# A change to a kernel

A Trainium2 kernel in Tile. Each change is traced through the code before it is run; then its result is given, and at the end why.

## The inputs

From the reference program:

~~~python
kernel_name = 'mk_decoder_preln_d2_seqx_r4_07c152'
~~~

The reference program's inputs, by name, type and shape:

~~~text
x: float32 [8, 512, 256]
ctx_1024: float32 [8, 512, 256]
mask_Bx1xSxS2_ik1: int32 [8, 1, 512, 512]
mask_BxS2_bk0: bool [8, 512]
L0_attn_Wq: float32 [256, 256]
L0_attn_Wk: float32 [256, 256]
L0_attn_Wv: float32 [256, 256]
L0_attn_gamma: float32 [1]
L0_xattn_adj: float32 [512, 512]
L0_xattn_Wq: float32 [256, 256]
L0_xattn_bq: float32 [256]
L0_xattn_Wk: float32 [256, 256]
L0_xattn_bk: float32 [256]
L0_xattn_Wv: float32 [256, 256]
L0_xattn_bv: float32 [256]
L0_xattn_Wo: float32 [256, 256]
L0_xattn_bo: float32 [256]
L0_ffn_wqkv: float32 [2, 256, 1536]
L0_ffn_q_scale: float32 [2, 64]
L0_ffn_k_scale: float32 [2, 64]
L0_ffn_wo: float32 [2, 512, 256]
L0_ffn_ln_g: float32 [2, 256]
L0_ffn_ln_b: float32 [2, 256]
L0_ffn_w1: float32 [2, 256, 1364]
L0_ffn_b1: float32 [2, 1364]
L0_ffn_w2: float32 [2, 682, 256]
L0_ffn_b2: float32 [2, 256]
L1_attn_wq: float32 [256, 256]
L1_attn_bq: float32 [256]
L1_attn_wk: float32 [256, 256]
L1_attn_bk: float32 [256]
L1_attn_wv: float32 [256, 256]
L1_attn_bv: float32 [256]
L1_attn_wo: float32 [256, 256]
L1_attn_bo: float32 [256]
L1_xattn_ln_gamma: float32 [256]
L1_xattn_ln_beta: float32 [256]
L1_xattn_Wq: float32 [256, 512]
L1_xattn_Wkv: float32 [256, 1024]
L1_xattn_Wout: float32 [512, 256]
L1_ffn_router_w: float32 [256, 8]
L1_ffn_w1: float32 [8, 256, 1024]
L1_ffn_w2: float32 [8, 1024, 256]
~~~

## The kernel

This version passes the check below. Parts that the changes do not touch are left out, as marked.

~~~python
import heapq
import itertools
from contextlib import ExitStack, contextmanager, nullcontext
import numpy as np
import concourse.bass as bass
import concourse.tile as tile
from concourse import bass_isa, mybir
from concourse.masks import make_identity
F32 = mybir.dt.float32
F32R = mybir.dt.float32r
BF16 = mybir.dt.bfloat16
I32 = mybir.dt.int32
# ... lines 13 to 18 left out
DRAM = bass.MemoryType.DRAM
P = 128
B, S, C = 8, 512, 256
NST = S // P
NT = B * NST
# ... lines 24 to 34 left out
class Decoder:
    def __init__(self, ctx, tc, t):
        self.tc, self.nc, self.t = tc, tc.nc, t
        nc = self.nc
        self.const = ctx.enter_context(tc.tile_pool(name="const", bufs=1))
        self.wpool = ctx.enter_context(tc.tile_pool(name="weights", bufs=2))
        self.psum = None
        self.dram = ctx.enter_context(tc.tile_pool(name="dram", bufs=1, space=DRAM))
# ... lines 43 to 55 left out
    def alloc(self, pool, shape, dtype, tag, bufs=None):
        self.n_names += 1
        return pool.tile(shape, dtype, tag=tag, name=f"{tag}_{self.n_names}", bufs=bufs)
    @contextmanager
    def banks(self, name="psum", bufs=2):
        with self.tc.tile_pool(name=name, bufs=bufs, space=PSUM, reuse_waits="tile") as self.psum:
# ... lines 62 to 79 left out
        ps = self.bank(tag)
# ... lines 81 to 118 left out
    def transposed_rows(self, pool, rows, tag, bufs=2):
# ... lines 120 to 186 left out
        ps = self.transpose4([o[:, i * P : (i + 1) * P] for i in range(n // P)], "pj")
# ... lines 188 to 194 left out
    def stage_self_attention(self, w):
        nc = self.nc
        wq, wk, wv = w
        with self.tc.tile_pool(name="sa", bufs=2) as pool:
# ... lines 199 to 201 left out
            for b in range(B):
                xn = self.alloc(pool, [P, NST, C], F32, "sa_xn")
# ... lines 204 to 258 left out
    def stage_cross_attention(self, w):
        nc, t = self.nc, self.t
        wq, wk, wv, wo = w
        with self.tc.tile_pool(name="xa", bufs=2) as pool:
# ... lines 263 to 271 left out
            for b in range(B):
# ... lines 273 to 276 left out
                mask = self.alloc(pool, [P, NST, S], I32, "xa_mask")
# ... lines 278 to 281 left out
                xn = self.alloc(pool, [P, NST, C], F32, "xa_xn", bufs=1)
# ... lines 283 to 358 left out
    def stage_local_transformer(self, w_attn, prefetch):
        nc, t = self.nc, self.t
        with self.tc.tile_pool(name="lt", bufs=1) as outer:
            y = self.alloc(outer, [P, NT, C], F32, "lt_y")
            with self.tc.tile_pool(name="lt0", bufs=1) as pool:
# ... lines 364 to 372 left out
    def local_attention(self, l, y, w):
        nc, t = self.nc, self.t
        wqkv, wo = w
        with self.tc.tile_pool(name="la", bufs=1) as pool:
            mask = self.alloc(pool, [P, 2 * P], F32, "la_mask")
# ... lines 378 to 484 left out
    def local_ffn(self, l, y, w, last):
        nc, t = self.nc, self.t
        w1, w2 = w
        with self.tc.tile_pool(name="lf", bufs=2, reuse_waits="tile") as pool:
# ... lines 489 to 591 left out
    def stage_quantized_attention(self, w):
        nc, t = self.nc, self.t
        with self.tc.tile_pool(name="qa", bufs=1) as pool:
# ... lines 595 to 603 left out
            with self.tc.tile_pool(name="qa1", bufs=2) as tmp:
# ... lines 605 to 675 left out
            with self.tc.tile_pool(name="qa2", bufs=2) as tmp:
# ... lines 677 to 688 left out
            with self.tc.tile_pool(name="qa3", bufs=1) as tmp:
# ... lines 690 to 698 left out
            with self.tc.tile_pool(name="qa4", bufs=2) as tmp:
# ... lines 700 to 711 left out
            with self.tc.tile_pool(name="qa5", bufs=2) as tmp:
# ... lines 713 to 750 left out
        ps = self.transpose4([xi[:, :P], xi[:, P:]])
# ... lines 752 to 850 left out
    def stage_media_attention(self, w, out):
        nc, t = self.nc, self.t
        wq, wkv, wo = w
        with self.tc.tile_pool(name="ma", bufs=2) as pool:
            gb = self.alloc(pool, [P, 4], F32, "ma_gb", bufs=1)
            nc.sync.dma_start(gb, t["e_ln"])
            xn = self.alloc(pool, [P, NT, C], F32, "ma_xn", bufs=1)
# ... lines 858 to 861 left out
            for b in range(B):
# ... lines 863 to 867 left out
                nc.sync.dma_start(keys, t["e_mask"][b : b + 1, :].broadcast_to([P, S]))
                bias = self.alloc(pool, [P, S], F32, "ma_bias")
                nc.vector.tensor_scalar(bias, keys, 0.0, BIG, ALU.is_equal, ALU.mult)
                for i in range(NST):
                    self.normalize(xn[:, b * NST + i, :], xn[:, b * NST + i, :], stats, b * NST + i)
                xnT = self.alloc(pool, [P, 2, S], F32, "ma_xnT")
                for c in range(2):
                    ps = self.transpose4([xn[:, b * NST + i, c * P : (c + 1) * P] for i in range(NST)])
# ... lines 876 to 905 left out
    def media_items(self, pool, b, i, qT, kT, v, bias, wo):
# ... lines 907 to 909 left out
        def item(h):
# ... lines 911 to 920 left out
            return dict(
                score=score, nk=S, bias=bias, sum=sums[:, h : h + 1],
# ... lines 923 to 936 left out
    def clear_slots(self):
        self.slots = self.alloc(self.dram, [2 * NEXP * CAP, C], F32, "slots")
        self.results = self.alloc(self.dram, [NEXP * CAP, C], F32, "results")
        with self.tc.tile_pool(name="zero", bufs=1) as pool:
# ... lines 941 to 946 left out
    def stage_moe(self, w, out):
        nc, t = self.nc, self.t
        with self.tc.tile_pool(name="moe", bufs=2) as pool:
# ... lines 950 to 952 left out
            with self.tc.tile_pool(name="route", bufs=2) as tmp:
# ... lines 954 to 969 left out
    def route(self, pool, slot_in, slot_out, weight):
        nc, t = self.nc, self.t
        def flat(tag):
            return self.alloc(pool, [P, NT], F32, tag, bufs=1)
# ... lines 974 to 978 left out
        xn = self.alloc(pool, [P, NT, C], F32, "moe_xn", bufs=1)
        logits = per_expert("moe_logits")
        for b in range(B):
            for i in range(NST):
                self.normalize(xn[:, b * NST + i, :], self.x[:, b * NST + i, :], stats, b * NST + i)
            xnT = self.transposed_rows(pool, xn[:, b * NST : (b + 1) * NST, :], "moe_xnT")
# ... lines 985 to 994 left out
        top, gate = flat("moe_top"), flat("moe_gate")
        nc.vector.tensor_reduce(top, logits, AX.X, ALU.max)
        top_bc = top.unsqueeze(2).broadcast_to([P, NT, NEXP])
        ex, hot = per_expert("moe_ex"), per_expert("moe_hot")
        nc.vector.tensor_tensor(ex, logits, top_bc, ALU.subtract)
        nc.scalar.activation(ex, ex, AF.Exp)
        nc.vector.tensor_reduce(gate, ex, AX.X, ALU.add)
# ... lines 1002 to 1006 left out
        which = flat("moe_which")
# ... lines 1008 to 1010 left out
        nc.vector.tensor_tensor(hot, e8, which.unsqueeze(2).broadcast_to([P, NT, NEXP]), ALU.is_equal)
# ... lines 1012 to 1026 left out
        step = 1
        while step < NT:
            nxt = self.alloc(pool, [P, NT, NEXP], F32, "moe_scan2")
            nc.vector.tensor_copy(nxt[:, :step, :], scan[:, :step, :])
            nc.vector.tensor_tensor(nxt[:, step:, :], scan[:, step:, :], scan[:, : NT - step, :], ALU.add)
            scan, step = nxt, step * 2
# ... lines 1033 to 1037 left out
        pos, keep, base = flat("moe_pos"), flat("moe_keep"), flat("moe_base")
        nc.vector.tensor_reduce(pos, place, AX.X, ALU.add)
        nc.vector.tensor_scalar(pos, pos, -1.0, None, ALU.add)
        nc.vector.tensor_scalar(keep, pos, float(CAP), None, ALU.is_lt)
        nc.vector.tensor_tensor(weight, gate, keep, ALU.mult)
# ... lines 1043 to 1046 left out
        spare = flat("moe_spare")
# ... lines 1048 to 1051 left out
        nc.vector.tensor_tensor(base, base, keep, ALU.mult)
        nc.vector.tensor_tensor(base, base, spare, ALU.add)
        nc.vector.tensor_copy(slot_in, base)
        for i in range(NT):
            nc.gpsimd.indirect_dma_start(
                self.slots, bass.IndirectOffsetOnAxis(ap=slot_in[:, i : i + 1], axis=0), xn[:, i, :], None
# ... lines 1058 to 1086 left out
class FastDecoder(Decoder):
# ... lines 1088 to 1092 left out
    AT_ONCE = 10**5
    NOWHERE = 8192.0
    def __init__(self, ctx, tc, t):
        super().__init__(ctx, tc, t)
        self.sums = self.alloc(self.dram, [self.N_SUMS, 4, S], F32, "sums")
        self.invs = self.alloc(self.dram, [self.N_SUMS, 4, S], F32, "invs")
# ... lines 1099 to 1107 left out
    def stage_self_attention(self, w, ahead):
        nc = self.nc
        wk, wq, wv = w
        self.ok = self.alloc(self.const, [P, 1], F32, "g_ok")
        nc.vector.memset(self.ok, 1.0)
        with self.tc.tile_pool(reuse_waits="tile", name="sa", bufs=2) as pool, self.tc.tile_pool(
            reuse_waits="tile", name="sps", bufs=2, space=PSUM
        ) as psum:
            gamma = self.alloc(pool, [P, 1], F32, "gamma", bufs=1)
            nc.sync.dma_start(gamma, self.t["a_gamma"].broadcast_to([P, 1]))
# ... lines 1118 to 1138 left out
            def norm(b):
# ... lines 1140 to 1142 left out
                d["xn"] = self.alloc(pool, [P, NST, C], F32, "sa_xn", bufs=3)
                for i in range(NST):
                    self.normalize(d["xn"][:, i, :], x[:, i, :], stats, i)
            def turn(b):
                d = held[b]
                d["xnT"] = self.alloc(pool, [P, 2, S], F32, "sa_xnT")
                for c in range(2):
                    ps = bank("pj")
                    for i in range(NST):
                        nc.tensor.transpose(
                            ps[:, i * P : (i + 1) * P], d["xn"][:, i, c * P : (c + 1) * P], self.ident
# ... lines 1154 to 1165 left out
            def project(b):
                d = held[b]
                d["u"] = self.alloc(pool, [P, 2, S], F32, "sa_u")
                for c in range(2):
                    ps = bank("pj")
                    for k in range(2):
                        nc.tensor.matmul(
                            ps, wu[:, k, c * P : (c + 1) * P], d["xnT"][:, k, :], start=(k == 0), stop=(k == 1)
                        )
                    self.evac(d["u"][:, c, :], ps)
# ... lines 1176 to 1186 left out
            def weigh(b):
                d = held[b]
                for j in range(NST):
# ... lines 1190 to 1200 left out
                    nc.vector.scalar_tensor_tensor(o, ps[:, :C], scale, d["xn"][:, j, :], ALU.mult, ALU.add)
# ... lines 1202 to 1208 left out
            self.x_ln = [self.alloc(self.const, [P, NT], F32, "x_ln_" + n) for n in ("mean", "rstd")]
# ... lines 1210 to 1213 left out
            project(0)
            values(0)
            for b in range(B):
                scores(b)
                if b + 1 < B:
                    turn(b + 1)
                    project(b + 1)
                    values(b + 1)
                weigh(b)
                if b + 2 < B:
# ... lines 1224 to 1230 stand in the diff
            ok = self.alloc(pool, [P, NT], F32, "sa_ok", bufs=1)
            nc.vector.tensor_scalar(ok, inv, 1.0 / self.SHIFTED_MAX, 1.0 / self.SHIFTED_MIN, ALU.max, ALU.min)
            nc.vector.tensor_tensor(ok, ok, inv, ALU.is_equal)
            least = self.alloc(pool, [P, 1], F32, "sa_least", bufs=1)
            nc.vector.tensor_reduce(least, ok, AX.X, ALU.min)
            nc.vector.tensor_tensor(self.ok, self.ok, least, ALU.min)
    def reserve(self, pool, *tiles):
        for tag, shape, bufs in tiles:
            self.alloc(pool, shape, F32, tag, bufs=bufs)
    def newest(self, engine):
        return next(i for i in reversed(self.nc.cur_bb.bb.instructions) if i.engine == engine)
    def in_turn(self):
        return self.tc.issue_after(self.newest(mybir.EngineType.PE))
    def together(self, n):
        yield 0
        last = next(i for i in reversed(self.nc.cur_bb.bb.instructions) if i.engine == mybir.EngineType.PE)
        with self.tc.issue_after(last), self.tc.high_priority(self.AT_ONCE):
            yield from range(1, n)
    def rsqrt(self, pool, out, v, tag):
        nc = self.nc
        t = self.alloc(pool, [P, v.shape[1]], F32, tag)
        nc.vector.tensor_scalar(out.bitcast(I32), v.bitcast(I32), -0.5, float(0x5F3759DF), ALU.mult, ALU.add)
# ... lines 1253 to 1256 left out
    def ln_pieces(self, pool, rows, out, tag):
# ... lines 1258 to 1267 left out
        def guess():
            nc.vector.tensor_copy(mean, mv[:, :, 0])
            nc.vector.tensor_scalar(var, mv[:, :, 1], EPS, None, ALU.add)
            nc.vector.tensor_scalar(
                rstd.bitcast(I32), var.bitcast(I32), -0.5, float(0x5F3759DF), ALU.mult, ALU.add
# ... lines 1273 to 1287 left out
    def clear_slots(self):
        self.slots = self.alloc(self.dram, [NEXP * CAP, self.WIDE], F32, "slots")
        self.sent = []
    def rows_done(self, b):
        self.due.append(b)
        while self.due and self.keep:
            self.keep(self.due.pop(0))
    def stage_cross_attention(self, ahead):
# ... lines 1296 to 1301 stand in the diff
        later = Background()
        early = ExitStack()
        first = early.enter_context(self.tc.tile_pool(reuse_waits="tile", name="xa0", bufs=2, side="right"))
        pool = first
        qsc = self.alloc(pool, [P, 2], F32, "x_qsc", bufs=1)
        qb = self.alloc(pool, [P, 4], F32, "x_qb", bufs=1)
# ... lines 1308 to 1315 left out
        yield
# ... lines 1317 to 1329 left out
        for e in range(2):
            nc.vector.tensor_tensor(
                qb[:, 2 * e : 2 * e + 2], bq, qsc[:, e : e + 1].broadcast_to([P, 2]), ALU.mult
# ... lines 1333 to 1335 left out
        ps = self.pj()
        for k in range(2):
            nc.tensor.matmul(ps[:1, :C], bv[:, k : k + 1], wo[:, k, :], start=(k == 0), stop=(k == 1))
        nc.vector.tensor_tensor(row, ps[:1, :C], bo, ALU.add)
        ps = self.pj()
        nc.tensor.matmul(ps[:, :C], self.ones[:1, :], row, start=True, stop=True)
# ... lines 1342 to 1367 stand in the diff
        def prepare(b):
            d = held[b] = {"v": v_pad[b % 2]}
            own = (first, second)[b % 2]
            def load():
                d["ctxT"] = self.alloc(first, [P, 2, S], F32, "x_ctxT")
# ... lines 1373 to 1387 stand in the diff
            def turn(c):
                ps = self.pj()
                for i in range(NST):
                    nc.tensor.transpose(
                        ps[:, i * P : (i + 1) * P], d["xn"][:, i, c * P : (c + 1) * P], self.ident
                    )
                nc.scalar.copy(d["xnT"][:, c, :], ps)
            def project(wt, src, g):
                ps = self.pj()
                for k in range(2):
                    nc.tensor.matmul(
                        ps, wt[:, k, g * P : (g + 1) * P], src[:, k, :], start=(k == 0), stop=(k == 1)
                    )
                return ps
            def queries(g):
                ps = project(wq, d["xnT"], g)
# ... lines 1404 to 1408 left out
            def keys(g):
                ps = project(wk, d["ctxT"], g)
# ... lines 1411 to 1418 left out
                nc.scalar.copy(
                    d["v"][:, i, :, 1:17], ps[:, :C].rearrange("p (h d) -> p h d", d=16)
                )
            K = [lambda g=g: keys(g) for g in range(2)]
            V = [lambda i=i: values(i) for i in range(NST)]
            T = [lambda c=c: turn(c) for c in range(2)]
# ... lines 1425 to 1431 stand in the diff
            yield [V[1]]
            yield [T[0]]
            yield [T[1], V[2]]
# ... lines 1435 to 1442 stand in the diff
                thunk()
            yield
        yield Ahead.MAIN
        with self.tc.tile_pool(reuse_waits="tile", name="xa", bufs=2) as pool, self.tc.tile_pool(
            reuse_waits="tile", name="xps", bufs=1, space=PSUM
        ) as psum:
# ... lines 1449 to 1453 left out
            def paced(thunk):
                with self.tc.issue_after(marks[-2]):
                    thunk()
            def scores(n):
                b, rest = divmod(n, 16)
                G, kt = divmod(rest, 4)
# ... lines 1460 to 1464 left out
                for m in self.together(4):
                    r = (m + 2) % 4
                    rows = slice(32 * r, 32 * r + 32)
                    nc.tensor.matmul(
                        pair[r // 2][:, r % 2, :], d["k"][rows, g, kt * P : (kt + 1) * P], d["q"][rows, e, g, :],
                        start=True, stop=True,
                    )
            def soften(n):
                b, rest = divmod(n, 16)
                kt = rest % 4
                d = held[b]
                for p in range(2):
                    ex = self.alloc(pool, [P, 2, 512], F32, "x_e", bufs=6)
                    nc.scalar.activation(ex, d["e"][rest][p], AF.Exp)
                    nc.vector.tensor_tensor(
                        ex, ex, d["share"][:, kt, :].unsqueeze(1).broadcast_to([P, 2, 512]), ALU.mult
                    )
                    d["e"][rest][p] = ex
                marks.append(self.newest(mybir.EngineType.DVE))
            def weigh(n):
                b, rest = divmod(n, 16)
                G, kt = divmod(rest, 4)
                g, e = divmod(G, 2)
                d = held[b]
                if kt == 0:
                    d["po"] = self.alloc(psum, [P, 512], F32, "po")
                ex = d["e"].pop(rest)
                for m in self.together(4):
                    r = (m + 2) % 4
                    nc.tensor.matmul(
                        d["po"][32 * r : 32 * r + 32, :], d["v"][:, kt, 8 * g + 2 * r + e, :],
                        ex[r // 2][:, r % 2, :], start=(kt == 0), stop=(kt == 3),
                    )
                if kt == 3:
# ... lines 1499 to 1512 left out
                    def divide(rows):
                        for r in range(4):
                            nc.sync.dma_start(wide[at[r], :], rows[r : r + 1, :].broadcast_to([16, S]))
# ... lines 1516 to 1540 left out
            for i in range(n + 2):
# ... lines 1542 to 1554 left out
                if i == 1:
                    ahead.step()
                if i == n - 14:
                    early.close()
                if i >= n - 12:
                    ahead.step(3)
            ahead.step(100)
# ... lines 1562 to 1566 left out
    def local_attention(self, l, y, ahead):
        nc, t = self.nc, self.t
        wqkv, wo = self.load_local_attention(l)
        yield
# ... lines 1571 to 1573 left out
        first = early.enter_context(self.tc.tile_pool(reuse_waits="tile", name="la0", bufs=2, side=sides[0]))
        tab = {}
        for n in ("cos", "sin"):
            tab[n] = self.alloc(first, [P, NST, 2, 64], F32, "la_" + n, bufs=1)
            nc.sync.dma_start(tab[n], t["c_rope_" + n].rearrange("(i p) j d -> p i j d", p=P))
        scale = self.alloc(first, [P, 2, 64], F32, "la_scale", bufs=1)
        for j, n in ((0, "c_qs"), (1, "c_ks")):
            nc.sync.dma_start(scale[:, j, :], t[n][l : l + 1, :].broadcast_to([P, 64]))
# ... lines 1582 to 1587 left out
        def turn(b, k):
            d = held.setdefault(b, {})
            if k == 0:
                d["hT"] = self.alloc(first, [P, 2, S], F32, "la_hT", bufs=1)
                d["v"] = self.alloc((first, second)[b % 2], [P, NST, S], F32, f"la_v{b % 2}", bufs=1)
                d["qkT"] = self.alloc((first, second)[b % 2], [P, 8, S], F32, f"la_qkT{b % 2}", bufs=1)
# ... lines 1594 to 1604 left out
        def project(b, i, j):
            d = held[b]
            if j == 0:
                d["rows", i] = self.alloc(first, [P, 2 * S], F32, "la_qk", bufs=4)
                d["sq"] = self.alloc(first, [P, 2 * S], F32, "la_sq")
            ps = self.pj()
            for k in range(2):
                nc.tensor.matmul(
                    ps, d["hT"][:, k, i * P : (i + 1) * P], wqkv[:, k, j * S : (j + 1) * S],
                    start=(k == 0), stop=(k == 1),
                )
            if j == 2:
                nc.scalar.copy(d["v"][:, i, :], ps)
            else:
                nc.scalar.activation(d["sq"][:, j * S : (j + 1) * S], ps, AF.Square)
                nc.scalar.copy(d["rows", i][:, j * S : (j + 1) * S], ps)
            if j == 1:
                d["sq", i] = d["sq"]
        def square(b, i):
            d = held[b]
            if i % 2 == 0:
                d["ss"] = self.alloc(first, [P, 2, 16], F32, "la_ss")
# ... lines 1627 to 1629 left out
        def root(b):
            d = held[b]
            d["rn"] = self.alloc(first, [P, 2, 16], F32, "la_rn")
            ss, rn = (x.rearrange("p i h -> p (i h)") for x in (d["ss"], d["rn"]))
            nc.vector.tensor_scalar(ss, ss, 1e-24, None, ALU.max)
            self.rsqrt(first, rn, ss, "la_rt")
        def rotate(b, i):
# ... lines 1637 to 1639 left out
            nc.vector.tensor_tensor(
                q3, q3, rn.unsqueeze(2).broadcast_to([P, 16, 64]), ALU.mult
            )
            q4 = qk.rearrange("p (j h d) -> p j h d", j=2, d=64)
            r = self.alloc(first, [P, 2 * S], F32, "la_r", bufs=1)
            r4 = r.rearrange("p (j h d) -> p j h d", j=2, d=64)
            cos = tab["cos"][:, i].unsqueeze(2).broadcast_to([P, 2, 8, 64])
            sin = tab["sin"][:, i].unsqueeze(2).broadcast_to([P, 2, 8, 64])
# ... lines 1648 to 1664 left out
        def prepare(b):
# ... lines 1666 to 1670 left out
            p, t, s, r = project, turn_heads, square, rotate
# ... lines 1672 to 1682 left out
        yield
        for thunks in prepare(0):
            for thunk in thunks:
                thunk()
                yield
        yield Ahead.MAIN
        with self.tc.tile_pool(
            reuse_waits="tile", name="la", bufs=2, side=sides[1]
        ) as pool, self.tc.tile_pool(reuse_waits="tile", name="lps", bufs=1, space=PSUM) as psum:
# ... lines 1692 to 1694 left out
            if l:
                self.reserve(psum, ("sc", two, 2), ("pj", one, 2), ("po", one, 1), ("sum", one, 1))
            else:
                self.reserve(psum, ("sum", one, 1), ("po", one, 1), ("sc", two, 2), ("pj", one, 2))
            mask = self.alloc(pool, [P, NST, P], F32, "la_mask", bufs=1)
            nc.gpsimd.memset(mask, 0.0)
            for j in range(NST):
                sign = -1 if j % 2 else 1
                nc.gpsimd.affine_select(
                    out=mask[:, j, :], in_=mask[:, j, :], pattern=[[sign, P]], compare_op=ALU.is_ge,
                    fill=BIG, base=0, channel_multiplier=-sign,
                )
            mask = mask.rearrange("p j k -> p (j k)")
            def scores(n):
# ... lines 1709 to 1721 left out
                for half, ps in enumerate(both):
                    n_cols = 384 if half else 512
                    ex = self.alloc(pool, [P, 2, 512], F32, "la_e", bufs=6)
                    with self.tc.high_priority(self.AT_ONCE):
                        nc.vector.tensor_tensor(
                            ex[:, :, :n_cols], ps[:, :, :n_cols],
                            mask[:, :n_cols].unsqueeze(1).broadcast_to([P, 2, n_cols]), ALU.add,
                        )
                    nc.scalar.activation(ex[:, :, :n_cols], ex[:, :, :n_cols], AF.Exp, scale=-1.0)
                    d["e", 2 * c + half] = ex
            def over_keys(out, lhsT, ex, half, jj):
                j = 2 * half + jj
                to = min((j + 2) * P, S)
                nc.tensor.matmul(
                    out[:, j * P : to], lhsT(j), ex[:, jj * 256 : jj * 256 + to - j * P],
                    start=(j == 0), stop=(j == 3), skip_group_check=True,
                )
            def weigh(n):
# ... lines 1740 to 1753 left out
                ps = self.alloc(psum, [P, 512], F32, "sum")
# ... lines 1755 to 1770 left out
            def project_out(b, i):
# ... lines 1772 to 1778 left out
                with self.tc.high_priority(self.AT_ONCE):
                    nc.vector.tensor_tensor(yt, yt, ps[:, :C], ALU.add)
            n = 8 * B
            ahead.step()
            for pair in range(0, n + 2, 2):
# ... lines 1784 to 1789 left out
                for i in (pair, pair + 1):
# ... lines 1791 to 1799 left out
                    if i > n - 6:
                        with self.in_turn():
                            ahead.step()
            ahead.step(100)
            later.drain()
    def local_ffn(self, l, y, ahead):
# ... lines 1806 to 1809 left out
        with self.tc.tile_pool(
            name="lf", bufs=2, reuse_waits="tile", side="left" if last else "right"
        ) as pool:
# ... lines 1813 to 1850 left out
            def scales(b):
                mv, before, own, next_ = held[b]["mv"], befores[b % 2], owns[b % 2], nexts[b % 2]
# ... lines 1853 to 1928 left out
            yield
            halves(0)
            yield
            scales(0)
            yield
            normal(0)
            yield
            turned(0)
            for f in range(NHC):
                yield
                chunk(0, f, lambda tag: self.pj())
            yield Ahead.MAIN
            with self.banks():
# ... lines 1942 to 1944 left out
                if last:
                    self.integers = ExitStack()
                    self.qpool = self.integers.enter_context(
                        self.tc.tile_pool(reuse_waits="tile", name="qw", bufs=1, side="right")
# ... lines 1949 to 1951 left out
                ahead.step()
                for b in range(B):
                    for f in range(NHC):
# ... lines 1955 to 1959 left out
                        if b >= B - 2:
                            ahead.step(2)
# ... lines 1962 to 1981 left out
                ahead.step(100)
    LOW = 2.0**22
    def integer_weights(self, pool, w):
# ... lines 1985 to 2016 left out
        with self.tc.tile_pool(reuse_waits="tile", name="qw0", bufs=2) as tmp:
            bias = self.alloc(tmp, [P, 4 * C], F32, "qw_bias", bufs=1)
            for j, n in enumerate(("d_bq", "d_bk", "d_bv", "d_bo")):
                nc.sync.dma_start(bias[:, j * C : (j + 1) * C], t[n].broadcast_to([P, C]))
# ... lines 2021 to 2049 left out
    def bias_parts(self, out, rb, inv, tag):
        nc, part = self.nc, self.ident[:, :3]
        n = rb.shape[1]
        with self.tc.tile_pool(reuse_waits="tile", name=tag, bufs=1) as tmp:
# ... lines 2054 to 2068 left out
    def stage_quantized_attention(self, w):
# ... lines 2070 to 2072 left out
        with tc.tile_pool(reuse_waits="tile", name="qa", bufs=1) as pool:
# ... lines 2074 to 2086 left out
            with tc.tile_pool(reuse_waits="tile", name="qa1", bufs=2) as tmp, tc.tile_pool(
                reuse_waits="tile", name="qp1", bufs=1, space=PSUM
            ) as psum:
                part = self.alloc(tmp, [P, B, 6], F32, "qa_part", bufs=1)
                self.kv = self.alloc(self.dram, [B, 2, P, NST * S], F32, "kv")
# ... lines 2092 to 2107 left out
                def rows(i):
                    ps = [self.alloc(psum, [P, B, P], BF16, "tr", bufs=2) for c in range(2)]
                    for half in range(2):
                        xn = self.alloc(tmp, [P, 4, C], F32, "qa_f", bufs=3)
                        xi = self.alloc(tmp, [P, 4, C], BF16, "qa_xi")
                        for j in range(4):
# ... lines 2114 to 2116 left out
                            eng.tensor_scalar(
                                xn[:, j, :], x_by_st[:, i, b], mean[:, i : i + 1], rstd[:, i : i + 1],
                                ALU.subtract, ALU.mult,
                            )
                        nc.vector.tensor_scalar(xn, xn, xs_inv, MAGIC, ALU.mult, ALU.add)
                        nc.scalar.activation(xi, xn, AF.Identity, bias=magic[:, 1:2])
# ... lines 2123 to 2184 left out
                def value_rows(i, half):
# ... lines 2186 to 2198 left out
                    nc.vector.tensor_tensor(
                        f, ps.rearrange("p a (b c) -> p (a b) c", c=C),
                        vrow.unsqueeze(1).broadcast_to([P, 4, C]), ALU.mult,
# ... lines 2202 to 2214 left out
            with tc.tile_pool(reuse_waits="tile", name="qa2", bufs=1) as tmp, tc.tile_pool(
                reuse_waits="tile", name="qp2", bufs=2, space=PSUM
            ) as psum:
                low = self.alloc(tmp, [P, 16, 4, B], BF16, "qa_low")
                nc.vector.tensor_scalar(
                    low, q["at"].unsqueeze(1).unsqueeze(3).broadcast_to([P, 16, 4, B]), -1.0, self.LOW,
# ... lines 2221 to 2249 left out
            with tc.tile_pool(reuse_waits="tile", name="qa3", bufs=2) as tmp, tc.tile_pool(
                reuse_waits="tile", name="qp3", bufs=4, space=PSUM
            ) as psum:
                ptop = self.integer_softmax(tmp, aw, qs, atop)
                room = self.alloc(pool, [P, 8, 2, S], F32, "qa_big")
                for _ in self.keys_values(tmp, psum, range(1, 6), room, "kv", 4):
                    pass
                ctx6 = self.context(room[:, 5], 6)
                groups = [(ctx6, 6, j, g) for j in range(2) for g in range(NST)]
                def project(tmp, psum, tag, count=1):
# ... lines 2260 to 2266 stand in the diff
                nc.vector.tensor_scalar(pr, pr, 127.0, None, ALU.mult)
            m_ = room.rearrange("p n a s -> p n (a s)").rearrange("p n (m c) -> p n m c", c=C)
            stay = ExitStack()
            late = stay.enter_context(tc.tile_pool(reuse_waits="tile", name="qx", bufs=1))
            ctx7 = self.context(self.alloc(late, [P, 2, S], F32, "qa_ctx"), 7)
# ... lines 2272 to 2275 left out
            with tc.tile_pool(reuse_waits="tile", name="qa4", bufs=2) as tmp, tc.tile_pool(
                reuse_waits="tile", name="qp4", bufs=1, space=PSUM
            ) as psum:
# ... lines 2279 to 2303 left out
                def weigh(n):
                    pT = held.pop(n)
# ... lines 2306 to 2323 left out
                for n in range(9):
# ... lines 2325 to 2329 left out
                    if n % 4 != 3:
                        project(tmp, psum, "tr")
                project(tmp, psum, "tr", 2)
# ... lines 2333 to 2344 left out
            with tc.tile_pool(reuse_waits="tile", name="qa5", bufs=2) as tmp, tc.tile_pool(
                reuse_waits="tile", name="qp5", bufs=1, space=PSUM
            ) as psum:
                orow = self.alloc(tmp, [P, C], F32, "qa_orow_s", bufs=1)
                for n in range(0, 8, 2):
# ... lines 2350 to 2366 left out
                    if n == 2:
                        self.bias_parts(brow, q["rb"][:, 3 * C :], osc_inv, "qa_b")
                        nc.vector.tensor_scalar(orow, q["wsc"][:, C:], osc, None, ALU.mult)
                for b in range(B):
                    ps = self.alloc(psum, [P, NST, C], F32, "pj", bufs=2)
                    for st in range(NST):
                        for c in range(2):
                            nc.tensor.matmul(
                                ps[:, st], mT[:, c, st, b], wT[:, c, 3 * C :], start=(c == 0), stop=False
                            )
# ... lines 2377 to 2387 stand in the diff
        self.w_media = super().load_media_attention()
        return self.w_media
    def context(self, out, b):
        self.nc.sync.dma_start(
            out, self.t["ctxT"].rearrange("(k p) n -> p k n", p=P)[:, :, b * S : (b + 1) * S]
        )
        return out
    def keys_values_group(self, pool, psum, ctxT, b, j, g, tag, bufs):
        nc, wkv = self.nc, self.w_media[1]
        ps = self.alloc(psum, [P, 1, S], F32, tag, bufs=bufs)
# ... lines 2398 to 2404 left out
        nc.sync.dma_start(self.kv[b, j][:, g * S : (g + 1) * S], o.rearrange("p a n -> p (a n)"))
    def keys_values(self, pool, psum, rows, room, tag, bufs, outs=None):
# ... lines 2407 to 2416 left out
        for i, b in enumerate(rows):
# ... lines 2418 to 2421 left out
            for j in range(2):
                for g in range(0, NST, n):
# ... lines 2424 to 2438 left out
                    nc.sync.dma_start(
                        self.kv[b, j][:, g * S : (g + n) * S], o.rearrange("p a n -> p (a n)")
                    )
                    yield
    def integer_softmax(self, pool, aw, qs, tops):
# ... lines 2444 to 2455 left out
        for i in range(4):
# ... lines 2457 to 2459 left out
            rows_bc = rows.unsqueeze(2).broadcast_to([P, n, B])
            e = self.alloc(pool, [P, n * B], F32, "is_e")
            f = self.alloc(pool, [P, n * B], F32, "is_f")
            pw = f.bitcast(I32)
# ... lines 2464 to 2487 left out
    def stage_media_attention(self, w, out):
# ... lines 2489 to 2491 left out
        with self.tc.tile_pool(reuse_waits="tile", name="ma", bufs=2) as pool, self.tc.tile_pool(
            reuse_waits="tile", name="mps", bufs=1, space=PSUM
        ) as psum:
# ... lines 2495 to 2502 left out
            def prepare(b):
                d = held[b] = {}
                def load():
                    d["k"] = self.alloc(pool, [P, 4, S], F32, "ma_kT")
                    d["v"] = self.alloc(pool, [P, NST, S], F32, "ma_v")
                    for j, n in enumerate("kv"):
                        nc.sync.dma_start(d[n].rearrange("p a n -> p (a n)"), self.kv[b, j])
                    stats = self.media_stats.pop(b, None) or self.twice_normal(pool, b)
                    d["xn"] = self.alloc(pool, [P, NST, C], F32, "ma_xn", bufs=1)
                    for i in range(NST):
                        self.normalize(d["xn"][:, i, :], self.x[:, b * NST + i, :], stats, i)
                    d["xnT"] = self.alloc(pool, [P, 2, S], F32, "ma_xnT")
                    d["q"] = self.alloc(pool, [P, 4, S], F32, "ma_qT")
                def turn(c):
                    ps = self.alloc(psum, [P, 512], F32, "pj", bufs=2)
                    for i in range(NST):
                        nc.tensor.transpose(
                            ps[:, i * P : (i + 1) * P], d["xn"][:, i, c * P : (c + 1) * P], self.ident
# ... lines 2521 to 2524 left out
                def project(out, wt, src, g):
                    ps = self.alloc(psum, [P, 512], F32, "pj", bufs=2)
                    for k in range(2):
                        nc.tensor.matmul(
                            ps, wt[:, k, g * P : (g + 1) * P], src[:, k, :], start=(k == 0), stop=(k == 1)
                        )
                    self.evac(out[:, g, :], ps)
                yield load
                for c in range(2):
                    yield lambda c=c: turn(c)
                for g in range(4):
                    yield lambda g=g: project(d["q"], wq, d["xnT"], g)
            def scores(n):
# ... lines 2538 to 2540 left out
                both = [self.alloc(psum, [P, 2, 512], F32, "sc", bufs=2) for kt in kts]
                for m in self.together(4):
                    kt, r = kts[m // 2], m % 2
                    rows = slice(64 * r, 64 * r + 64)
                    nc.tensor.matmul(
                        both[m // 2][:, r, :], d["k"][rows, c, kt * P : (kt + 1) * P], d["q"][rows, c, :],
                        start=True, stop=True,
                    )
                for kt, ps in zip(kts, both):
                    ex = d[4 * c + kt] = self.alloc(pool, [P, 2, 512], F32, "ma_e", bufs=4)
# ... lines 2551 to 2561 stand in the diff
                d = held[b]
                if kts[0] == 0:
                    d["po"] = self.alloc(psum, [P, 512], F32, "po")
                exs = [d.pop(4 * c + kt) for kt in kts]
                for m in self.together(4):
                    kt, r = kts[m // 2], m % 2
                    nc.tensor.matmul(
                        d["po"][64 * r : 64 * r + 64, :],
                        d["v"][:, kt, 128 * c + 64 * r : 128 * c + 64 * r + 64], exs[m // 2][:, r, :],
                        start=(kt == 0), stop=(kt == 3),
# ... lines 2572 to 2584 left out
                ps = self.alloc(psum, [P, 512], F32, "sum")
                for r in self.together(4):
                    nc.tensor.matmul(
                        ps[32 * r : 32 * r + 32, :], self.ones[:, :32], d["sum", c - 1 + r // 2][:, r % 2, :],
# ... lines 2589 to 2600 left out
            def spread_sums(d, c):
                ps = self.alloc(psum, [P, 512], F32, "sum")
                for r in self.together(2):
                    nc.tensor.matmul(
                        ps[64 * r : 64 * r + 64, :], self.ones[:, :64], d["sum", c][:, r, :],
# ... lines 2606 to 2648 left out
    def twice_normal(self, pool, b, kept=None):
        nc = self.nc
        mean, rstd, var = self.ln_stats(
            pool, lambda i: [self.x[:, b * NST + i, :]], NST, "ma_ln", with_var=True
        )
        var2 = self.alloc(pool, [P, NST], F32, "ma_var2")
        rstd2 = self.alloc(pool, [P, NST], F32, "ma_rstd2")
        nc.vector.tensor_tensor(var2, var, rstd, ALU.mult)
        nc.vector.tensor_tensor(var2, var2, rstd, ALU.mult)
        nc.vector.tensor_scalar(var2, var2, EPS, None, ALU.add)
        self.rsqrt(pool, rstd2, var2, "ma_t2")
        if kept is None:
            kept = [mean, rstd2]
        else:
            kept = [self.alloc(kept, [P, NST], F32, f"ma_s{b}_{j}", bufs=1) for j in range(2)]
            nc.vector.tensor_copy(kept[0], mean)
        nc.vector.tensor_tensor(kept[1], rstd2, rstd, ALU.mult)
        return kept
    def routing(self, pool, psum, later, out):
# ... lines 2668 to 2681 left out
        def route(b):
            d = {}
            x = self.x[:, b * NST : (b + 1) * NST, :]
            def flat(tag):
                return self.alloc(pool, [P, NST], F32, "mo_" + tag, bufs=1)
# ... lines 2687 to 2720 left out
            def choose():
                gate = d["rows"][:, :, 2 * C]
                top, which = flat("top"), d.setdefault("which", flat("which"))
                ex, hot = d["logits"], d.setdefault("hot", per_expert("hot"))
                nc.vector.tensor_reduce(top, d["logits"], AX.X, ALU.max)
                wide = top.unsqueeze(2).broadcast_to([P, NST, NEXP])
                nc.vector.tensor_tensor(hot, d["logits"], wide, ALU.is_equal)
                nc.vector.tensor_tensor(ex, ex, wide, ALU.subtract)
                nc.scalar.activation(ex, ex, AF.Exp)
                nc.vector.tensor_tensor(hot, hot, e8, ALU.mult)
                nc.vector.tensor_reduce(which, hot, AX.X, ALU.min)
                nc.vector.tensor_tensor(
                    hot, e8, which.unsqueeze(2).broadcast_to([P, NST, NEXP]), ALU.is_equal
                )
                nc.vector.tensor_reduce(top, ex, AX.X, ALU.add)
# ... lines 2736 to 2742 left out
            def place():
# ... lines 2744 to 2758 left out
                pos, keep, slot = flat("pos"), flat("keep"), flat("slot")
                nc.vector.tensor_reduce(pos, at, AX.X, ALU.add)
                nc.vector.tensor_scalar(keep, pos, float(CAP), None, ALU.is_le)
# ... lines 2762 to 2765 left out
                nc.vector.tensor_tensor(slot, slot, keep, ALU.mult)
# ... lines 2767 to 2795 left out
    def stage_moe(self, w, out):
        nc = self.nc
        with self.tc.tile_pool(reuse_waits="tile", name="moe", bufs=2) as pool, self.tc.tile_pool(
# ... lines 2799 to 2873 left out
    def times_rows(self, pool, out, o, rows, later):
# ... lines 2875 to 2877 left out
        for r in range(n):
            part = slice(r * P // n, (r + 1) * P // n)
            nc.sync.dma_start(wide[part, :], rows[r : r + 1, :].broadcast_to([P // n, S]))
        later.add(2, lambda: nc.gpsimd.tensor_tensor(out, o, wide, ALU.mult))
    def guard(self, pool, psum):
# ... lines 2883 to 2885 left out
        self.bad = self.alloc(self.const, [1, 1], I32, "g_bad")
# ... lines 2887 to 2896 left out
        ps = self.alloc(psum, [P, 512], F32, "tr")
# ... lines 2898 to 2901 left out
class Ahead:
# ... lines 2903 to 2905 left out
    def step(self, n=1):
        while n and not self.at_main:
            self.at_main = next(self.gen) is self.MAIN
            n -= 1
    def run(self):
        self.step(10**6)
        assert next(self.gen, None) is None
class Background:
# ... lines 2914 to 2918 left out
    def tick(self, most):
        while most and self.heap and self.heap[0][0] <= self.now:
# ... lines 2921 to 3084 left out
~~~

## The check

Each version is built for the chip and then run in the instruction-level simulator with its race detector on. The run must end, and the outputs must be finite and agree with the reference within bounds. A version can fail by a data race, a semaphore race, a deadlock, NaN or inf, wrong values, a read of memory that it has not written, or a refusal by the build. The simulator fills memory that was never written with NaN and refuses most reads of bytes that still belong to an earlier tile. Tile gives a tile its slot at its first write; tiles of one tag take their slots in the order in which the code first writes them, while other ready work may be reordered; a deadlock over slots is found when the kernel is built.

## Change 1, to the kernel above

~~~diff
--- before.py
+++ after.py
@@ -1224,7 +1224,7 @@
                     norm(b + 2)
                 if b > 0:
                     means(b - 1)
-                    ahead.step(4)
+                    ahead.step(3)
                     self.rows_done(b - 1)
             means(B - 1)
             self.rows_done(B - 1)
@@ -1296,6 +1296,7 @@
         nc, t = self.nc, self.t
         self.due, self.keep = [], None
         xn_kept = self.alloc(self.dram, [B, P, NST * C], F32, "xn_kept")
+        tables = self.alloc(self.dram, [B, P, NST * S], F32, "x_tables")
         wq, wk, wv, wo = self.load_cross_attention()
         self.away = self.alloc(self.dram, [B, P, NST, C], F32, "away")
         yield
@@ -1342,26 +1343,24 @@
         nc.vector.tensor_copy(bias, ps[:, :C])
         yield
         held = {}
+        def flat(x):
+            return x.rearrange("p a n -> p (a n)")
         def keep(b):
+            share = self.alloc(first, [P, NST, S], F32, "x_tab" if b % 2 else "x_share0", bufs=1)
+            mask = share.bitcast(I32)
+            nc.sync.dma_start(mask, t["x_maskT"][b].rearrange("(k p) q -> p k q", p=P))
             x = self.x[:, b * NST : (b + 1) * NST, :]
-            xn = self.alloc(first, [P, NST, C], F32, "x_xn", bufs=2)
+            xn = self.alloc(first, [P, NST, C], F32, "x_xn", bufs=1)
             for i in range(NST):
                 self.normalize(xn[:, i, :], x[:, i, :], self.x_ln, b * NST + i)
-            nc.sync.dma_start(xn_kept[b], xn.rearrange("p a n -> p (a n)"))
+            nc.sync.dma_start(xn_kept[b], flat(xn))
             nc.gpsimd.tensor_tensor(x, x, bias.unsqueeze(1).broadcast_to([P, NST, C]), ALU.add)
-        self.keep = keep
-        tables = self.alloc(self.dram, [B, P, NST * S], F32, "x_tables")
-        for b in range(B):
-            share = self.alloc(first, [P, NST, S], F32, "x_share", bufs=2)
-            mask = share.bitcast(I32)
-            nc.sync.dma_start(mask, t["x_maskT"][b].rearrange("(k p) q -> p k q", p=P))
             for k in range(NST):
                 nc.vector.scalar_tensor_tensor(
                     share[:, k, :], mask[:, k, :], 0.0, adj[:, k, :], ALU.not_equal, ALU.mult
                 )
-            nc.sync.dma_start(tables[b], share.rearrange("p a n -> p (a n)"))
-            if b % 2:
-                yield
+            nc.sync.dma_start(tables[b], flat(share))
+        self.keep = keep
         empty = self.alloc(pool, [P, self.WIDE], F32, "x_empty", bufs=1)
         nc.gpsimd.memset(empty, 0.0)
         nc.gpsimd.memset(empty[:, self.WIDE - 1 :], self.NOWHERE)
@@ -1373,15 +1372,16 @@
                 nc.sync.dma_start(
                     d["ctxT"], t["ctxT"].rearrange("(k p) n -> p k n", p=P)[:, :, b * S : (b + 1) * S]
                 )
-                d["share"] = self.alloc(first, [P, NST, S], F32, "x_share", bufs=2)
-                nc.sync.dma_start(d["share"].rearrange("p a n -> p (a n)"), tables[b])
                 nc.sync.dma_start(
                     self.slots[b * CAP : (b + 1) * CAP, :].rearrange("(p r) c -> p r c", p=P),
                     empty.unsqueeze(1).broadcast_to([P, CAP // P, self.WIDE]),
                 )
+            def share():
+                d["share"] = self.alloc(own, [P, NST, S], F32, f"x_share{b % 2}", bufs=1)
+                nc.sync.dma_start(flat(d["share"]), tables[b])
             def rows():
-                d["xn"] = self.alloc(first, [P, NST, C], F32, "x_xn", bufs=2)
-                nc.sync.dma_start(d["xn"].rearrange("p a n -> p (a n)"), xn_kept[b])
+                d["xn"] = self.alloc(first, [P, NST, C], F32, "x_xn", bufs=1)
+                nc.sync.dma_start(flat(d["xn"]), xn_kept[b])
                 d["xnT"] = self.alloc(first, [P, 2, S], F32, "x_xnT", bufs=1)
                 d["q"] = self.alloc(own, [P, 2, 2, S], F32, f"x_q{b % 2}", bufs=1)
                 d["k"] = self.alloc(own, [P, 2, S], F32, f"x_k{b % 2}", bufs=1)
@@ -1425,7 +1425,7 @@
             Q = [lambda g=g: queries(g) for g in range(2)]
             yield [load, rows]
             yield []
-            yield [K[0]]
+            yield [K[0], share]
             yield []
             yield [K[1]]
             yield [V[0]]
@@ -1435,8 +1435,6 @@
             yield [Q[0]]
             yield [Q[1]]
             yield [V[3]]
-            yield []
-            yield []
         second = None
         for group in prepare(0):
             for thunk in group:
@@ -2260,7 +2258,7 @@
                     for group in groups[:count]:
                         self.keys_values_group(tmp, psum, *group, tag, 4)
                     del groups[:count]
-                project(tmp, psum, "kv", 5)
+                project(tmp, psum, "kv", 3)
                 ps_, _ = self.scaled(pool, ptop, 1.0 / 128.0 / 127.0, "qa_ps")
                 pr = one("qa_pr")
                 nc.vector.reciprocal(pr, ptop)
@@ -2377,11 +2375,14 @@
                         nc.tensor.matmul(ps[:, st], ones[:, :P], brow, start=False, stop=True)
                     project(tmp, psum, "tr")
                     o = self.alloc(tmp, [P, NST, C], F32, "qa_o")
-                    nc.vector.tensor_tensor(o, ps, orow.unsqueeze(1).broadcast_to([P, NST, C]), ALU.mult)
                     x = self.x[:, b * NST : (b + 1) * NST, :]
-                    (nc.gpsimd if b in (2, 4, 6) else nc.vector).tensor_tensor(x, x, o, ALU.add)
+                    with self.tc.issue_after(ahead) if b else nullcontext():
+                        nc.vector.tensor_tensor(o, ps, orow.unsqueeze(1).broadcast_to([P, NST, C]), ALU.mult)
+                        (nc.gpsimd if b in (2, 4, 6) else nc.vector).tensor_tensor(x, x, o, ALU.add)
                     if b == 0:
-                        self.media_stats = {b: self.twice_normal(tmp, b, self.const)}
+                        with self.tc.high_priority(self.AT_ONCE):
+                            self.media_stats = {b: self.twice_normal(tmp, b, self.const)}
+                        ahead = self.newest(mybir.EngineType.DVE)
             stay.close()
         self.integers.close()
     def load_media_attention(self):
@@ -2551,11 +2552,10 @@
                     nc.scalar.activation(
                         ex, ps, AF.Exp, bias=bias[:, b * NST + kt : b * NST + kt + 1], scale=0.125
                     )
-                    if kt == 0:
+                    if kt == 1:
                         d["sum", c] = self.alloc(pool, [P, 2, 512], F32, "ma_esum", bufs=3)
-                        nc.gpsimd.tensor_copy(d["sum", c], ex)
-                    else:
-                        nc.vector.tensor_tensor(d["sum", c], d["sum", c], ex, ALU.add)
+                    if kt:
+                        nc.vector.tensor_tensor(d["sum", c], d[4 * c] if kt == 1 else d["sum", c], ex, ALU.add)
             def weigh(n):
                 b, rest = divmod(n, 8)
                 c, kts = rest // 2, (2 * (rest % 2), 2 * (rest % 2) + 1)
~~~

### Trace

1. The hunks in order.
- Self attention: `ahead.step(4)` becomes `ahead.step(3)` in the trips with b > 0.
- Cross attention head: `tables`, a DRAM tile `[B, P, NST * S]`, is allocated earlier, beside `xn_kept`.
- `keep(b)` now builds the mask table too. It uses tag `x_tab` for odd b and `x_share0` for even b, both `bufs=1`. `x_xn` goes from two slots to one. The separate tables loop, with its four `yield`s, is removed. `self.keep = keep` now stands directly before `empty`.
- `load` loses the share fetch. A new thunk `share` fills `x_share{b % 2}` from `tables[b]` in `own`. `rows` uses the single `x_xn` slot.
- The group list puts `share` beside `K[0]` and loses two trailing empty groups.
- Quantized stage: `project(tmp, psum, "kv", 5)` becomes 3.
- qa5: `issue_after(ahead)` wraps the output multiply and add for b > 0, and `twice_normal` is raised in priority.
- Media attention: the sum starts with `d[4 * c]` plus `ex` at kt == 1, and the Pool copy at kt == 0 is gone.

2. The first hunk. Trips b = 1..7 give 7 * 3 = 21 resumptions instead of 28. Whatever remains of the generator would be run by later calls, some of them in lines left out. Fewer resumptions alone lose no work. What matters is where each resumption falls relative to `self.rows_done(b - 1)`, which follows `ahead.step(3)` in each trip.

3. The `tables` move. The name is bound before `keep` is defined, so `keep` and `share` both see it. The writes of `tables[b]` now occur only inside `keep(b)`. The writes of `xn_kept[b]` were already only there: `nc.sync.dma_start(xn_kept[b], flat(xn))`.

4. Who calls `keep`? The generator starts with `self.due, self.keep = [], None`. The printed caller is `while self.due and self.keep: self.keep(self.due.pop(0))` in `rows_done`. So before `self.keep = keep` runs, `due` only collects numbers and no `keep(b)` has been traced. `keep(0)` can first be traced at the next `rows_done`, after the current `ahead.step` returns.

5. Question: does the generator pause between `self.keep = keep` and the first reader of `xn_kept[0]`? Following one resumption after the change, it starts at the `yield` after `nc.vector.tensor_copy(bias, ps[:, :C])`. It runs `held = {}`, defines `flat` and `keep`, and sets `self.keep = keep`. It allocates `empty`, does the two Pool memsets, and defines `prepare`.
The old hunk ends at line 1367 and `def prepare(b)` is line 1368, so nothing unseen stands between them. Then come `second = None` and `for group in prepare(0):`. Inside `prepare`, only definitions and the lists K, V, T and Q precede `yield [load, rows]`. Lines 1404-1408 and 1411-1418 fall within the nested `queries`, `keys` and `values`. The loop runs every thunk of a group and only then reaches its own `yield`. So `load()` and `rows()` run in the same resumption that sets `self.keep`.

6. What `rows()` does for b = 0: it allocates `x_xn` and issues `nc.sync.dma_start(flat(d["xn"]), xn_kept[b])`, a read of `xn_kept[0]`. By step 4 no `keep(0)` has been traced, whichever trip this is and however many `yield`s the left-out lines hold. `self.keep` was None until a few lines earlier in this same uninterrupted run. No write of `xn_kept[0]` exists in the program before the read. The generator cannot hand over to `rows_done` between them.

7. Did the version before have the gap? There, `self.keep = keep` was followed by the tables loop with `if b % 2: yield`, at b = 1, 3, 5, 7, so four pauses. With four resumptions per trip, at least one `rows_done` lies between setting `keep` and running `rows()` once the trips with b > 0 are reached. That call drains `due`, including 0. The deleted loop carried this ordering as well as the tables. Nothing in the new text takes its place: the added empty pauses are none, and `[load, rows]` is still the first group.

8. Can Tile still order it? Dependencies are tracked from the access history in the order of tracing. The DMA read of `xn_kept[0]` comes first, and `keep(0)`'s store comes later, so the store waits on the read as write-after-read. The read has no producer. Memory never written is NaN in the simulator, and the first write has not come. The read therefore touches unwritten memory on every schedule.

9. `share` for b = 0 runs two resumptions after `rows`. Within a `step(3)`, that may be before or after the `rows_done` that traces `keep(0)`. If the setting resumption is first of three, `tables[0]` is read unwritten too. The phase depends on lines left out, so this second case is only possible.

10. Slots of `x_share0` and `x_xn`. Tile `share(0)` takes `x_share0` and is held through `soften` of batch 0. A later `keep(2)` needs the same slot, so its table waits for cross attention of batch 0. That work reads batch 0's own k, q and table, and nothing printed makes it wait on `keep(2)`. For `x_xn`, `keep(0)` would wait for the transposes of `rows(0)`, which need banks and the loaded rows only. No cycle is shown in the printed lines. The delay is a cost, not a demonstrated deadlock.
For odd b, `x_tab` lives in `first` and `x_share1` in `second`, so they are separate tags. Mask conversion is in place: `mask` is a bitcast view of `share`, read and written at the same element by `scalar_tensor_tensor`, as before.

11. Quantized stage. `groups` holds 8 entries. Taking 3 at first leaves 5. In qa4, n over 0..8 with `n % 4 != 3` takes 7 single calls, and further calls slice an empty or shortened list, so `del groups[:count]` is safe. Every group is consumed.

12. qa5. At b = 0 the context is `nullcontext()`, and the conditional evaluates `issue_after(ahead)` only when b is nonzero. `ahead` is set at the end of trip 0 from the newest Vector instruction. Here the edge from later instructions to an earlier one closes no cycle.

13. Media sums. At kt = 1, `d[4 * c]` is the exponential stored at kt = 0. `weigh` pops it with `d.pop(4 * c + kt)`. `scores` for kts (0, 1) stores both and forms the sum in the same call, before any `weigh` of that pair. At kt = 2 and 3 the running sum is used. Sum of four terms is unchanged, and both inputs are fp32 in SBUF on the Vector engine.

14. Weighing. The read of `xn_kept[0]` in `rows()` precedes any write in program order, certainly and on every schedule, early in the kernel. The read of `tables[0]` is a possible second instance of the same kind. The slot reuse and the later hunks show no fault. The forecast is a read of memory never written.

Verdict before the run: it reads memory that it has not written, or goes out of bounds (chance of passing: 6 in 100).

### Result

The version produced NaN or inf.

~~~text
NonfiniteError: xn_kept_8_86 has 131072 nan elements, 100%
~~~

## Trying a fix

Step 6 found it: `xn_kept_8_86`, the tile of `xn_kept`, is read before `keep(0)`; 131072 is one batch, 128 * 4 * 256, all NaN. The repair must trace `keep(0)` before `rows()`, which also closes step 9's `tables[0]`, whatever the resumption phase.

~~~diff
--- before.py
+++ after.py
@@ -1361,5 +1361,9 @@
                 )
             nc.sync.dma_start(tables[b], flat(share))
+        while not self.due:
+            yield
         self.keep = keep
+        while self.due:
+            keep(self.due.pop(0))
         empty = self.alloc(pool, [P, self.WIDE], F32, "x_empty", bufs=1)
         nc.gpsimd.memset(empty, 0.0)
~~~

The generator now waits until `rows_done(0)` has filled `due`, and traces `keep(0)` itself before `rows()` and `share()`. Any waiting ends by trip 2, where 18 resumptions remain for the 13 needed to reach `Ahead.MAIN`. Later batches go through `rows_done`. Tags and sizes are unchanged, but `x_xn` is taken in a new order, and `keep(2)` may wait on batch 0. A slot deadlock or a hidden later fault is the remaining risk. Chance of passing: 80 in 100.

The patched version passed the check.

The pass confirms that draining `due` before `prepare(0)` cures the first read; it was not run on a chip. "Later batches go through `rows_done`" assumes that `due` holds only 0 at the drain: if `due` already holds 0 and 1, the generator's drain traces both. That 18 resumptions remain also assumes that the left-out lines let the generator reach the wait by trip 2. The patch gives up only resumptions spent waiting; the quantized, qa5 and media hunks were never tested alone.

## Why change 1 failed

The deciding rule comes from the code and from Tile's tracking in traced order: a read traced before its writer has no producer and gets no wait. The four pauses of the removed loop had let a `rows_done` in between. The NaN is the simulator's fill. A chip (not run) would load whatever that DRAM held as batch 0's normalized rows, so its results could not be relied on.

The trace in hindsight. The forecast before the run was right, with the real cause. Steps 5 and 6 decided it, and they hold. The recounts hold too: 21 resumptions against 28, 8 groups less 3 leaving 5, and 7 single calls in qa4. The result settles the first read but not step 9's possible read of `tables[0]`, which depends on left-out lines; the patched version excludes it, as the drained `keep(0)` stores `tables[0]` before `share`. Step 10's doubt about a slot cycle had rested on printed lines; the failing version reached the simulator, so its build found no deadlock over slots, and the patched version, which keeps the same tags and counts, passed.

To carry over. When a change removes a loop with `yield`s from a generator that shares work with its caller through a callback, check that each buffer the callback writes is still written, in traced order, before the generator's next read of it.
